# A change to a kernel

A Trainium2 kernel in raw Bass. Each change is traced through the code before it is run; then its result is given, and at the end why.

## The inputs

From the reference program:

~~~python
kernel_name = 'mk_metaformer_d1_conv_nchw1024_r2_1088f7'
~~~

The reference program's inputs, by name, type and shape:

~~~text
x: float32 [4, 512, 24, 24]
L0_conv_global_token: float32 [1, 1, 128]
L0_conv_in_proj_w: float32 [512, 128]
L0_conv_conv_w: float32 [256, 4]
L0_conv_conv_b: float32 [256]
L0_conv_x_proj_w: float32 [40, 256]
L0_conv_dt_proj_w: float32 [256, 8]
L0_conv_dt_proj_b: float32 [256]
L0_conv_A_log: float32 [256, 16]
L0_conv_D: float32 [256]
L0_conv_out_proj_w: float32 [128, 256]
L0_ffn_gate_w: float32 [8, 512]
L0_ffn_w1: float32 [8, 512, 1024]
L0_ffn_w2: float32 [8, 1024, 512]
L0_ffn_w3: float32 [8, 512, 1024]
L0_ffn_sw1: float32 [1, 512, 1024]
L0_ffn_sw2: float32 [1, 1024, 512]
L0_ffn_sw3: float32 [1, 512, 1024]
~~~

## The kernel

This version passes the check below. Parts that the changes do not touch are left out, as marked.

~~~python
import concourse.bass as bass
from concourse import mybir
from contextlib import ExitStack
def kernel_body(nc, x, token, in_w, conv_w, conv_b, xp_w, dtp_w, dtp_b,
                                     A_log, D_skip, out_w, gate_w, w1, w2, w3, sw1, sw2, sw3, out):
    fp32, bf16, i32 = mybir.dt.float32, mybir.dt.bfloat16, mybir.dt.int32
    ALU, ACT, AX = mybir.AluOpType, mybir.ActivationFunctionType, mybir.AxisListType
    ds = bass.ds
    P = 128
    B, C, H, W = x.shape
    R = 2
    RR = R * R
    PIX = H * W
    HALF = in_w.shape[0] // 2 // P
    NS = A_log.shape[1]
# ... lines 16 to 21 left out
    T = CP * RR
    NCH = B * JC
# ... lines 24 to 32 left out
    PH = 8
    WRING = 3
    BATCH = 3
# ... lines 36 to 46 left out
    NPH = NS // 2
# ... lines 48 to 57 left out
    with ctx:
        def sb(name, shape, dt=fp32):
            return ctx.enter_context(nc.sbuf_tensor(name, shape, dt))
        def sem(name):
            return ctx.enter_context(nc.semaphore(name))
# ... lines 63 to 112 left out
        yd = sb("yd", [P, HALF, T])
# ... lines 114 to 153 left out
        pair = [ctx.enter_context(nc.psum_tensor(f"pair{k}", [P, 2, 512], fp32)) for k in range(3)]
        single = [ctx.enter_context(nc.psum_tensor(f"single{k}", [P, 512], fp32)) for k in range(2)]
        bank = [pair[k // 2][:, k % 2, :] for k in range(6)] + [single[k][:, :] for k in range(2)]
        Yt, Dt = bank[0], pair[2]
# ... lines 158 to 172 left out
        e_w1 = [sem(f"e_piece_loaded{k}") for k in range(WRING)]
        e_w2 = [sem(f"e_batch_loaded{k}") for k in range(4)]
        e_ps = sem("e_piece_in_psum")
        e_h1, e_sil = sem("e_h1_copied"), sem("e_silu")
        e_act, e_y = sem("e_gated"), sem("e_y_added")
        f_mean, f_cen, f_sq, f_var, f_ln, f_rsq = (sem("f_" + n) for n in
                                                   "mean centred squared var ln rsqrt".split())
        f_st = sem("f_variance_copied")
        f_mc, b_mc = sem("f_mean_copied"), sem("b_mean_copied")
        f_y2 = sem("f_rsqrt_squared")
        f_nw = sem("f_newton_step")
        f_seq = sem("f_seq_written")
        f_hist = sem("f_hist_copied")
        f_ups, f_zps = sem("f_u_in_psum"), sem("f_z_in_psum")
        f_u, f_zc = sem("f_u_silu"), sem("f_z_copied")
        f_z = sem("f_z_silu")
        f_bcps, f_dtps = sem("f_bc_in_psum"), sem("f_dt_in_psum")
        f_hi, f_res, f_mid, f_lo = (sem("f_bc_" + n) for n in "hi residue mid lo".split())
        f_rank = sem("f_rank_copied")
        f_abs = sem("f_abs_relu")
        f_exp = sem("f_exp")
        f_ln1 = sem("f_ln1p")
        f_one, f_e1 = sem("f_one_plus"), sem("f_one_plus_less_1")
        f_dt1 = sem("f_dt_step")
        f_dt, f_dtu = sem("f_dt"), sem("f_dtu")
        m_B = sem("m_B_in_psum")
        m_dA = sem("m_dA")
        m_C = [sem("m_C_loaded" + str(r)) for r in range(2)]
        m_dts, m_dtus = sem("m_dt_stored"), sem("m_dtu_stored")
        m_dtR = [sem("m_dt_spread" + str(h)) for h in range(HALF)]
        m_dtuR = [sem("m_dtu_spread" + str(h)) for h in range(HALF)]
        f_cr, f_cst = sem("f_c_rows_copied"), sem("f_c_rows_stored")
        m_dBu0, m_dBu = sem("m_dBu_half0"), sem("m_dBu")
        m_h0, m_h = sem("m_h_half0_scanned"), sem("m_h_scanned")
# ... lines 207 to 212 stand in the diff
        b_st = sem("b_variance_copied")
        b_y2 = sem("b_rsqrt_squared")
        b_nw = sem("b_newton_step")
        b_xn = sem("b_normalised")
        b_tr, b_rows, b_lps, b_log = (sem("b_" + n) for n in
                                      "transposed rows_copied logits_in_psum logits".split())
        b_out = [sem("b_rows_stored0"), sem("b_rows_stored1")]
        r_ch = sem("routing_step")
        r_exp = sem("r_exp")
        r_ps = sem("r_counts_in_psum")
        r_cp = sem("r_counts_copied")
        r_done = sem("routed")
        r_place = sem("r_places_known")
        r_sc, r_tab, r_idx = sem("r_slots_scattered"), sem("r_slots_loaded"), sem("r_slot_tokens_cast")
        r_gix, r_aix = sem("r_gather_index"), sem("r_add_index")
        t_xps, t_xT = sem("t_x_transposed"), sem("t_xT_copied")
        t_h, t_silu, t_act = sem("t_h_in_psum"), sem("t_silu"), sem("t_act")
        t_aps, t_aT = sem("t_act_transposed"), sem("t_actT_copied")
        t_yps, t_y = sem("t_y_in_psum"), sem("t_y_copied")
        t_g = [sem("t_x_gathered0"), sem("t_x_gathered1")]
        t_add = [sem("t_y_added0"), sem("t_y_added1")]
        c_ld = [sem(f"c_sum_loaded{b}") for b in range(B)]
        c_ps, c_x = sem("c_transposed"), sem("c_added")
        c_out = sem("c_out_stored")
        u12 = u2[:, :, :].rearrange("p k t -> p (k t)")
        xin = [u12[:, k * C:(k + 1) * C] for k in range(2)]
        xT = [zz[:, k * C:(k + 1) * C].rearrange("p (r t) -> p r t", r=RR) for k in range(2)]
        sil = [XA[:, k * 512:(k + 1) * 512] for k in range(2)]
        act = [sp4[:, k * 512:(k + 1) * 512] for k in range(2)]
        actT = [sp4[:, (2 + k) * 512:(3 + k) * 512].rearrange("p (k t) -> p k t", k=4) for k in range(2)]
        yout = [sp4[:, (4 + k) * 512:(5 + k) * 512] for k in range(2)]
        ysum = [WALL[0:CP, b * JC * C:(b + 1) * JC * C].rearrange("p (j c) -> p j c", j=JC) for b in range(B)]
        rt = [WS0[0:CP, k * NCH * E:(k + 1) * NCH * E] for k in range(6)]
        cmp3 = WS0[0:CP, 1536:1536 + NCH * E * E]
# ... lines 247 to 266 left out
        def after(eng, s, count):
            if not (isinstance(count, int) and count <= 0):
                eng.wait_ge(s, count)
# ... lines 270 to 290 left out
        def _(sp):
# ... lines 292 to 338 left out
            def load_batch(n):
                first = BATCH * n % (3 * PH)
                sp.dma_start(wr2[:, n % 4, :, :, :].rearrange("p n k m -> p n (k m)"),
                             wsd[first:first + BATCH].rearrange("s p m -> p s m")).then_inc(e_w2[n % 4], 16)
# ... lines 343 to 367 left out
            def spread_dt(g, k, h):
                sp.wait_ge(m_dts, 16 * (HALF * g + h + 1))
                sp.sem_inc(s_sp_passed, 1)
                after(sp, m_dA, NS * (g - 1) + (h + 1) * NPH)
                spread_rows(dtR, k, 0, h, m_dtR[h])
            def spread_dtu(g, k, h):
                sp.wait_ge(m_dtus, 16 * (HALF * g + h + 1))
                sp.sem_inc(s_sp_passed, 1)
                after(sp, m_dBu, NS * (g - 1) + (h + 1) * NPH)
# ... lines 377 to 388 left out
            def batch(b, first, last):
                for j in range(JC):
                    g, k = b * JC + j, j % 2
                    front = not (last and j == JC - 1)
                    def weights(at):
                        for q in range(PH):
                            if FETCH_AT[j % GC][q] == at and not first and not (last and j == JC - 1 and q + WRING >= PH):
# ... lines 396 to 403 left out
                    if not (first and j < 3):
# ... lines 405 to 420 left out
                    if first and j < 4:
                        pieces_of_shared(j)
                    if first and 0 < j < 5:
                        zero_rows(5 * (j - 1), min(5 * j, TOK // P + 1))
                    if first and j == 4:
# ... lines 426 to 441 left out
            sp.wait_ge(m_y, NPH * NCH)
# ... lines 443 to 477 left out
        def _(pool):
# ... lines 479 to 509 left out
            def softplus_tail(n, g, k):
# ... lines 511 to 522 left out
                    pool.tensor_tensor(dt[:, h, :], dt[:, h, :], relx[:, h, :], ALU.add).then_inc(f_dt, 1)
                if n in (7, 8):
                    h = n - 7
                    if h == 0:
                        pool.wait_ge(f_dt, HALF * (g + 1))
                        pool.wait_ge(f_u, 2 * g + 2)
                    pool.tensor_tensor(dtu[:, h, :], dt[:, h, :], u[k][:, h, :], ALU.mult).then_inc(f_dtu, 1)
            def newton(g, stat, st_sem, y2_sem, nw_sem):
                pool.wait_ge(st_sem, g + 1)
                pool.wait_ge(y2_sem, g + 1)
                pool.tensor_tensor(stat[:, 3, :], stat[:, 3, :], stat[:, 0, :], ALU.mult).then_inc(nw_sem, 1)
                pool.wait_ge(nw_sem, 3 * g + 1)
                on_a_count()
                pool.tensor_scalar(stat[:, 3, :], stat[:, 3, :], -0.5, 1.5, ALU.mult, ALU.add).then_inc(nw_sem, 1)
                pool.wait_ge(nw_sem, 3 * g + 2)
                pool.tensor_tensor(stat[:, 3, :], stat[:, 3, :], stat[:, 2, :], ALU.mult).then_inc(nw_sem, 1)
            def history(g, k, start):
                after(pool, f_zps, 2 * (g - 1))
                if start:
                    on_a_count()
                    pool.tensor_copy(seq[k][:, 0:HIST], tokh[:, :]).then_inc(f_hist, 1)
                else:
                    pool.wait_ge(f_seq, g)
                    on_a_count()
                    pool.tensor_copy(seq[k][:, 0:HIST], seq[1 - k][:, T:T + HIST]).then_inc(f_hist, 1)
            def sequence(g, k):
                pool.wait_ge(f_nw, 3 * g + 3)
                after(pool, f_zps, 2 * (g - 1))
                pool.wait_ge(f_cen, g + 1)
                sview = seq[k][:, HIST:].rearrange("p (h a w e) -> p a e h w", h=HC, a=R, w=W)
                cview = cen.rearrange("p (a e) (h w) -> p a e h w", a=R, h=HC)
                rview = st[:, 3, :].rearrange("p (h w) -> p h w", h=HC).unsqueeze(1).to_broadcast([P, R, HC, W])
                for a in range(R):
                    done = pool.tensor_tensor(sview[:, a], cview[:, a], rview, ALU.mult)
                done.then_inc(f_seq, 1)
# ... lines 558 to 563 stand in the diff
                                   ALU.mult).then_inc(b_xn, 1)
            def centre(b, j, mean, mc_sem, copied, done, dst, free, count):
                pool.wait_ge(mc_sem, copied)
                after(pool, free, count)
                on_a_count()
                pool.tensor_tensor(dst, xchunk(b, j), mean[:, :].unsqueeze(1).to_broadcast([P, RR, CP]),
                                   ALU.subtract).then_inc(done, 1)
            def front_centre(g, b, j):
                centre(b, j, mcp, f_mc, g - 1, f_cen, cen, f_seq, g)
            def back_centre(g, b, j):
                pool.wait_ge(b_mc, g + 1)
                on_a_count()
                pool.tensor_tensor(xn(j), xchunk(b, j), mcp2[:, :].unsqueeze(1).to_broadcast([P, RR, CP]),
                                   ALU.subtract).then_inc(b_cen, 1)
            pool.wait_ge(s_in, 16 * 14)
            history(0, 0, True)
            newton(0, st, f_st, f_y2, f_nw)
            sequence(0, 0)
            history(1, 1, False)
            newton(1, st, f_st, f_y2, f_nw)
            sequence(1, 1)
            low_part(0, 0)
            front_centre(2, 0, 2)
            for n in range(NS):
                softplus_tail(n, 0, 0)
            def batch(b, first, last):
                for j in range(JC):
                    g, k = b * JC + j, j % 2
                    front = not (last and j == JC - 1)
# ... lines 593 to 598 stand in the diff
                        m = n % RING
                        pool.wait_ge(m_h, i + 1)
                        if n == 0:
                            pool.wait_ge(m_C[k], 16 * NQ * (b * (JC // 2) + j // 2 + 1))
                        after(pool, m_y, NPH * g + (n - RING) // 2 + 1)
                        pool.tensor_tensor(hC[m], hs[:, (NS * j + n) % HRING, :, :],
                                           Cs[k][:, n % NPH // 2, :].unsqueeze(1).to_broadcast([P, HALF, T]),
                                           ALU.mult).then_inc(m_hC, 1)
                        if front1 and n == 1:
                            newton(g + 2, st, f_st, f_y2, f_nw)
                        if front1 and n == 2:
                            history(g + 2, k, j == JC - 2)
# ... lines 611 to 616 stand in the diff
                            back_centre(g - 2, lb, lj)
                        if front0 and n == 10:
                            front_centre(g + 3, b if j < JC - 3 else b + 1, (j + 3) % JC)
                        if late and n == 14:
                            newton(g - 2, st2, b_st, b_y2, b_nw)
# ... lines 622 to 627 stand in the diff
            normalise(NCH - 2, JC - 2)
            back_centre(NCH - 1, B - 1, JC - 1)
            newton(NCH - 1, st2, b_st, b_y2, b_nw)
            normalise(NCH - 1, JC - 1)
            pool.wait_ge(r_place, 1)
            pool.wait_ge(s_slots, 16)
            for g in range(NCH):
                for s in range(2):
                    pool.indirect_dma_start(
                        out=slots, out_offset=bass.IndirectOffsetOnAxis(ap=dsti[:, s, g:g + 1], axis=0),
                        in_=pk[:, s, g, :], in_offset=None).then_inc(r_sc, 16)
            pool.wait_ge(r_sc, 16 * 2 * NCH)
            pool.dma_start(tab[:, :, :].rearrange("p t a -> p (t a)"), slots.rearrange("(p t) a -> p (t a)", p=P)).then_inc(r_tab, 16)
            pool.wait_ge(r_tab, 16)
            pool.tensor_copy(tabi[:, :], tab[:, :, 0]).then_inc(r_idx, 1)
            pool.wait_ge(r_idx, 1)
            pool.wait_ge(s_zero, 16 * 5)
            pool.wait_ge(m_du, HALF * NCH)
            pool.wait_ge(b_out[0], 16 * (NCH // 2))
            pool.wait_ge(b_out[1], 16 * (NCH // 2))
            def gather(t, k):
                if not (isinstance(t, int) and t < 2):
                    pool.wait_ge(t_xps, t - 1)
                on_a_count()
                pool.tensor_copy(gix[:, k:k + 1], tabi[:, ds(t, 1)]).then_inc(r_gix, 1)
                pool.wait_ge(r_gix, t + 1)
                on_a_count()
                pool.indirect_dma_start(out=xin[k], out_offset=None, in_=xrows,
                                        in_offset=bass.IndirectOffsetOnAxis(ap=gix[:, k:k + 1], axis=0)).then_inc(t_g[k], 16)
            def add_rows(t, k):
                after(pool, t_add[1 - k], (t + k) * 8)
                on_a_count()
                pool.tensor_copy(aix[:, k:k + 1], tabi[:, ds(t, 1)]).then_inc(r_aix, 1)
                pool.wait_ge(t_y, t + 1)
# ... lines 662 to 678 left out
        def _(sc):
# ... lines 680 to 692 left out
            def z_copy(g, r, h):
                sc.wait_ge(f_zps, 2 * g + h + 1)
                if h == 0:
                    after(sc, b_yd, 2 * (g - 1))
                nsc.activation(z[r][:, h, :], M1[:, 0:T], ACT.Copy).then_inc(f_zc, 1)
            def silu_z(g, r):
                sc.wait_ge(f_zc, 2 * g + 2)
                nsc.activation(z[r][:, :, :], z[r][:, :, :], ACT.Silu).then_inc(f_z, 1)
            def bc_hi(g, k):
                sc.wait_ge(f_bcps, g + 1)
                after(sc, m_B, NPH * (g - 1))
                after(sc, f_dtps, 2 * g)
                nsc.activation(dtr[:, :], M0[RK:RK + RANK, 0:T], ACT.Copy).then_inc(f_rank, 1)
                nsc.activation(S[k][:, :], M0[0:3 * BC, 0:T], ACT.Copy).then_inc(f_hi, 1)
                after(sc, f_cst, 16 * g)
                nsc.activation(bcrow[:, :], M0[0:BC, 0:T], ACT.Copy).then_inc(f_cr, 1)
            def bc_mid(g, k):
                sc.wait_ge(f_res, g + 1)
                nsc.activation(S[k][0:2 * BC, :], Rm[:, :], ACT.Copy).then_inc(f_mid, 1)
# ... lines 712 to 718 left out
            def exps(g):
                sc.wait_ge(f_abs, 2 * g + 2)
                after(sc, m_dts, 16 * HALF * g)
                after(sc, m_dtus, 16 * HALF * g)
                nsc.activation(expx[:, :, :], absx[:, :, :], ACT.Exp, scale=-1.0).then_inc(f_exp, 1)
                sc.wait_ge(f_exp, g + 1)
                nsc.activation(onex[:, :, :], expx[:, :, :], ACT.Identity, bias=1.0).then_inc(f_one, 1)
                nsc.preload_act_table_set("natural_log")
                nsc.activation(lnx[:, :, :], expx[:, :, :], ACT.Ln, bias=1.0).then_inc(f_ln1, 1)
                sc.wait_ge(f_one, g + 1)
                nsc.activation(onex[:, :, :], onex[:, :, :], ACT.Copy, bias=-1.0).then_inc(f_e1, 1)
                exp_and_ln()
            def square(g, cen_done, sq_done, src, dst, var_done):
                sc.wait_ge(cen_done, g + 1)
                after(sc, var_done, g)
                nsc.activation(dst, src, ACT.Square).then_inc(sq_done, 1)
            def rsqrt(g, stat, st_sem, ln_sem, rsq_sem, y2_sem, free, count):
                sc.wait_ge(st_sem, g + 1)
                nsc.activation(stat[:, 1, :], stat[:, 0, :], ACT.Ln).then_inc(ln_sem, 1)
                sc.wait_ge(ln_sem, g + 1)
                after(sc, free, count)
                nsc.activation(stat[:, 2, :], stat[:, 1, :], ACT.Exp, scale=-0.5).then_inc(rsq_sem, 1)
                sc.wait_ge(rsq_sem, g + 1)
                nsc.activation(stat[:, 3, :], stat[:, 2, :], ACT.Square).then_inc(y2_sem, 1)
            def front_rsqrt(g):
                rsqrt(g, st, f_st, f_ln, f_rsq, f_y2, f_seq, g)
            def back_rsqrt(g):
                rsqrt(g, st2, b_st, b_ln, b_rsq, b_y2, b_xn, g)
            def mean_copy(g, dst, ps, mean_sem, mc_sem, cen_sem):
                sc.wait_ge(mean_sem, g + 1)
                after(sc, cen_sem, g)
                nsc.activation(dst[:, :], ps, ACT.Copy).then_inc(mc_sem, 1)
            def out_copy(g, b, j):
                sc.wait_ge(b_ops, g + 1)
                ov = M0[:, 0:T].rearrange("p (h a w e) -> p a e h w", h=HC, a=R, w=W)
                for a in range(R):
# ... lines 755 to 760 stand in the diff
                nsc.activation(rows[:, :], ps[0:CP, :], ACT.Copy).then_inc(b_rows, 1)
            def logits(g, ps):
                sc.wait_ge(b_lps, g + 1)
                dst = Lg[:, g, :] if isinstance(g, int) else Lg[:, ds(g, 1), :].rearrange("p a e -> p (a e)")
                nsc.activation(dst, ps[0:CP, 0:E], ACT.Copy).then_inc(b_log, 1)
            def h1_copy(G, q, ps):
                sc.wait_ge(e_ps, 3 * PH * G + q + 1)
                nsc.activation(act8[:, q, :], ps, ACT.Copy).then_inc(e_h1, 1)
            def shared_silu(G):
                sc.wait_ge(e_h1, PH * (G + 1))
                nsc.activation(act8[:, :, :], act8[:, :, :], ACT.Silu).then_inc(e_sil, 1)
            def y_to_x(G, b, half, r, ps):
                sc.wait_ge(e_ps, 3 * PH * G + 2 * PH + 2 * r + 2)
                nsc.activation(xgroup(b, half, r), ps, ACT.Copy).then_inc(e_y, 1)
            def carry_pair(g, j, q):
                i = NS * g + 2 * q
                s = (NS * j + 2 * q) % HRING
                sc.wait_ge(m_h, i + 2)
                nsc.activation(carry[:, 2 * q:2 * q + 2, :], hs[:, s:s + 2, :, T - 1], ACT.Copy).then_inc(m_carry, 1)
            sc.wait_ge(s_setup, SETUP + 1)
            for h in range(HALF):
                nsc.activation(u[1][:, h, 0:1], M0[:, h:h + 1], ACT.Silu, bias=cb[:, h:h + 1])\
                   .then_inc(s_setup, 1)
            sc.wait_ge(s_setup, SETUP + 4)
            nsc.activation(S[1][:, 0:1], M0[0:3 * BC, 4:5], ACT.Copy)
            nsc.activation(dtr[:, 0:1], M0[RK:RK + RANK, 4:5], ACT.Copy).then_inc(s_setup, 1)
            sc.wait_ge(s_setup, SETUP + 6)
            nsc.activation(S[1][0:2 * BC, 0:1], Rm[:, 0:1], ACT.Copy).then_inc(s_setup, 1)
            sc.wait_ge(s_setup, SETUP + 9)
            for h in range(HALF):
                nsc.activation(absx[:, h, 0:1], M0[:, 12 + h:13 + h], ACT.Abs, bias=db[:, h:h + 1])
                nsc.activation(relx[:, h, 0:1], M0[:, 12 + h:13 + h], ACT.Relu, bias=db[:, h:h + 1])\
                   .then_inc(s_setup, 1)
            sc.wait_ge(s_setup, SETUP + 11)
# ... lines 795 to 813 left out
            def batch(b, first, last):
                for j in range(JC):
# ... lines 816 to 819 left out
                    late = not (first and j < 2)
                    behind = not (first and j == 0)
                    late3 = not (first and j < 3)
                    bb, bj = (b if j else b - 1), (j - 1) % JC
                    lj = (j - 2) % JC
                    for n in range(NS):
                        i = NS * g + n
                        h, q, c = n // NPH, n % NPH // 2, 2 * (n % 2)
                        if q == 0 and c == 0:
                            sc.wait_ge(m_dtR[h], 16 * NQ * (g + 1))
                        after(sc, m_h, i - AHEAD + 1)
                        for e in range(2):
                            a = nsc.activation(dA[(NS * j + n) % AHEAD][:, e, :], dtR[:, h * NQ + c + e, :], ACT.Exp,
                                               scale=AnR[:, c + e, h, q:q + 1])
                        a.then_inc(m_dA, 1)
                        if n % 2 == 0:
                            if n >= HRING:
                                carry_pair(g, j, (n - HRING) // 2)
                            elif not (first and j == 0):
                                carry_pair(g - 1, (j - 1) % JC, (n + NS - HRING) // 2)
                        if front1 and n == 1:
                            square(g + 2, f_cen, f_sq, cen, sq, f_var)
                        if not first:
                            G, phase = group_of(b, j), j % GC
                            for q in range(PH):
                                if phase == H1_OUT[q] // NS and n == H1_OUT[q] % NS:
                                    h1_copy(G, q, E1)
                        if n == 2:
                            if front:
                                silu_u(g + 1, 1 - k)
                            silu_z(g, k)
                            if not first and j % GC == 1:
                                shared_silu(group_of(b, j))
                            exp_and_ln()
                        if front and n == 4:
                            bc_hi(g + 1, 1 - k)
                        if front and n == 5:
# ... lines 857 to 862 stand in the diff
                            abs_relu(g + 1, 0)
                            exps(g + 1)
                        if front and n == 8:
                            bc_mid(g + 1, 1 - k)
                        if front and n == 12:
                            z_copy(g + 1, (j + 1) % 2, 0)
                        if front and n == 14:
                            z_copy(g + 1, (j + 1) % 2, 1)
                        if n == 10:
                            if late:
                                sc.wait_ge(b_mean, g - 1)
                            if late3:
                                logits(g - 3, M1)
                            if late:
                                mean_copy(g - 2, mcp2, M1[:, STAT:STAT + CP], b_mean, b_mc, b_cen)
                        if late and n == 14:
                            square(g - 2, b_cen, b_sq, xn(lj), sq2, b_var)
                        if n == 11:
                            if behind:
                                out_copy(g - 1, bb, bj)
                            if front0:
                                mean_copy(g + 3, mcp, M0[:, STAT:STAT + CP], f_mean, f_mc, f_cen)
                        if late3 and n == 3:
# ... lines 886 to 891 stand in the diff
            mean_copy(NCH - 2, mcp2, bank[5][:, STAT:STAT + CP], b_mean, b_mc, b_cen)
            h1_copy(L0, 0, EE[0])
            out_copy(NCH - 1, B - 1, JC - 1)
            square(NCH - 2, b_cen, b_sq, xn(JC - 2), sq2, b_var)
            h1_copy(L0, 1, EE[1])
            mean_copy(NCH - 1, mcp2, M0[:, STAT:STAT + CP], b_mean, b_mc, b_cen)
            back_rsqrt(NCH - 2)
            rows_copy(NCH - 3, 1, bank[4])
            h1_copy(L0, 2, EE[0])
            square(NCH - 1, b_cen, b_sq, xn(JC - 1), sq2, b_var)
            h1_copy(L0, 3, EE[1])
            h1_copy(L0, 4, EE[0])
            back_rsqrt(NCH - 1)
            h1_copy(L0, 5, EE[1])
            rows_copy(NCH - 2, 0, bank[5])
            logits(NCH - 2, bank[0])
            h1_copy(L0, 6, EE[0])
            h1_copy(L0, 7, EE[1])
            logits(NCH - 1, M0)
            rows_copy(NCH - 1, 1, bank[4])
            sc.wait_ge(r_ch, 2)
            nsc.activation(rt[1], rt[0], ACT.Exp).then_inc(r_exp, 1)
            shared_silu(L0)
            for r in range(RR):
                y_to_x(L0, B - 1, 0, r, EE[r % 2])
            for q in range(PH):
                h1_copy(L1, q, EE[q % 2])
            shared_silu(L1)
            for r in range(RR):
                y_to_x(L1, B - 1, 1, r, EE[r % 2])
            def xT_copy(t, k):
                sc.wait_ge(t_xps, t + 1)
                nsc.activation(xT[k].rearrange("p r t -> p (r t)"), bank[4][:, :], ACT.Copy).then_inc(t_xT, 1)
            def silu(t, q):
                sc.wait_ge(t_h, 2 * t + q + 1)
# ... lines 927 to 929 left out
            def y_copy(t, k):
# ... lines 931 to 933 left out
                nsc.activation(yout[k], bank[7][:, :], ACT.Copy).then_inc(t_y, 1)
            def tile(t, k, behind=True, ahead=True):
# ... lines 936 to 939 left out
                if behind:
                    y_copy(t - 1, 1 - k)
            sc.wait_ge(b_yd, 2 * NCH)
            sc.wait_ge(m_dtus, 16 * HALF * NCH)
            xT_copy(0, 0)
            tile(0, 0, behind=False)
# ... lines 946 to 954 left out
        def _(v):
            nv = nc.vector
            v.wait_ge(s_setup, 1)
            nv.tensor_scalar(An[:, :, :], An[:, :, :], -1.0, None, ALU.mult).then_inc(s_setup, 1)
            for h in range(HALF):
                for tap in range(TAPS):
                    last = nv.tensor_scalar(wsc[h][:, tap, :], in_raw[:, h, :], cw[:, h, tap:tap + 1], None, ALU.mult)
# ... lines 962 to 964 left out
            for h in range(HALF):
                dg = nv.tensor_scalar(Dg[:, h, :], ident[:, :], Dk[:, h:h + 1], None, ALU.mult)
# ... lines 967 to 981 left out
            v.wait_ge(s_setup, SETUP + 13)
            nv.scalar_tensor_tensor(out=onex[:, :, 0], in0=onex[:, :, 0], scalar=-1.0, in1=expx[:, :, 0],
                                    op0=ALU.add, op1=ALU.subtract).then_inc(s_setup, 1)
            v.wait_ge(s_setup, SETUP + 14)
            nv.tensor_tensor(lnx[:, :, 0], lnx[:, :, 0], onex[:, :, 0], ALU.subtract).then_inc(s_setup, 1)
            v.wait_ge(s_setup, SETUP + 15)
            nv.tensor_tensor(lnx[:, :, 0], lnx[:, :, 0], relx[:, :, 0], ALU.add).then_inc(s_setup, 1)
            v.wait_ge(s_setup, SETUP + 16)
            nv.tensor_tensor(lnx[:, :, 0], lnx[:, :, 0], u[1][:, :, 0], ALU.mult).then_inc(s_setup, 1)
            v.wait_ge(s_setup, SETUP + 18)
            nv.tensor_copy(du0[:, :, :].rearrange("p c h -> p (c h)"), M0[:, 32:32 + NQ * HALF]).then_inc(s_setup, 1)
            v.wait_ge(s_setup, SETUP + 19)
            h0v = h0[:, :, :].rearrange("p (h q s) e -> p h q s e", h=HALF, q=NQ)
            for h in range(HALF):
                for c in range(NQ):
                    last = nv.tensor_scalar(h0v[:, h, :, c // 2, c % 2], M0[:, 16:16 + NQ], du0[:, c, h:h + 1], None, ALU.mult)
            last.then_inc(s_setup, 1)
            def variance(g, stat, var_sem, st_sem, nw_sem, ps, eps):
                v.wait_ge(var_sem, g + 1)
                after(v, nw_sem, 3 * g)
                nv.tensor_scalar(stat[:, 0, :], ps, eps, None, ALU.add).then_inc(st_sem, 1)
            def front_variance(g, ps):
                variance(g, st, f_var, f_st, f_nw, ps, EPS_C)
            def back_variance(g, ps):
                variance(g, st2, b_var, b_st, b_nw, ps, EPS_T)
            def centre(g, b, j, mean_sem, done, dst, ps, free, count):
                v.wait_ge(mean_sem, g + 1)
                after(v, free, count)
                nv.tensor_tensor(dst, xchunk(b, j), ps.unsqueeze(1).to_broadcast([P, RR, CP]),
                                 ALU.subtract).then_inc(done, 1)
            def residue(g, k):
                v.wait_ge(f_hi, g + 1)
                v.wait_ge(f_cr, g + 1)
                v.wait_ge(f_rank, g + 1)
# ... lines 1016 to 1026 stand in the diff
                nv.tensor_tensor(act8[:, q, :], act8[:, q, :], ps, ALU.mult).then_inc(e_act, 1)
            v.wait_ge(s_setup, TOKEN_DONE)
            v.wait_ge(s_x0, 16)
            for g in range(2):
                centre(g, 0, g, f_mean, f_cen, cen, bank[g][:, 0:CP], f_seq, g)
                front_variance(g, bank[2 + g][:, 0:CP])
            v.wait_ge(s_w2, 16)
            for r in range(RR):
                last = nv.tensor_copy(w2p[:, r * IK * P:(r + 1) * IK * P].rearrange("p (k m) -> p k m", k=IK),
                                      hs_all[:, 0:IK * C].rearrange("p (k m r) -> p r k m", k=IK, r=RR)[:, r, :, :])
            last.then_inc(s_w2p, 1)
            residue(0, 0)
            v.wait_ge(s_x, 16 * (B - 1))
            def batch(b, first, last):
                for j in range(JC):
                    g, k = b * JC + j, j % 2
                    front = not (last and j == JC - 1)
                    front1 = not (last and j >= JC - 2)
                    front0 = not (last and j >= JC - 3)
                    late = not (first and j < 2)
                    behind = not (first and j == 0)
                    bb, bj = (b if j else b - 1), (j - 1) % JC
                    for n in range(NS):
                        i = NS * g + n
                        m = (NS * j + n) % HRING
                        h, ph, c = n // NPH, n // 2, 2 * (n % 2)
                        Bq = Bb[ph % 2]
                        stat = Bq[:, STAT:STAT + CP]
                        if n % 2 == 0:
                            v.wait_ge(m_B, NPH * g + ph + 1)
                        if front1 and n == 0:
                            front_variance(g + 2, stat)
                        if late and n == 14:
                            back_variance(g - 2, stat)
                        if n % NPH == 0:
                            v.wait_ge(m_dtuR[h], 16 * NQ * (g + 1))
                        dBu = (Dt[:, 0, 0:T], Dt[:, 1, 0:T])
                        after(v, m_h0, i)
                        nv.tensor_tensor(dBu[0], dtuR[:, h * NQ + c, :], Bq[:, 0:T], ALU.mult).then_inc(m_dBu0, 1)
                        after(v, m_h, i)
# ... lines 1067 to 1076 stand in the diff
                            r = Y_OUT.index(n)
                            v.wait_ge(e_ps, 3 * PH * group_of(b, j) + 2 * PH + 2 * r + 2)
                            xv = xgroup(b - 1, j // GC, r)
                            nv.tensor_tensor(xv, xv, E1, ALU.add).then_inc(e_y, 1)
                        v.wait_ge(m_dA, i + 1)
                        after(v, m_hC, i - HRING + 1)
                        after(v, m_carry, NPAIR * g + (n - HRING) // 2 + 1)
                        for e in range(2):
                            init = (h0 if j == 0 else carry)[:, n, e:e + 1]
                            v.wait_ge((m_dBu0, m_dBu)[e], i + 1)
                            scan = nv.tensor_tensor_scan(hs[:, m, e, :], dA[(NS * j + n) % AHEAD][:, e, :],
# ... lines 1088 to 1094 stand in the diff
            def link(ins):
                step[0] += 1
                ins.then_inc(r_ch, 1)
                v.wait_ge(r_ch, step[0])
            Lv = Lg[:, :, :]
            ge, eg = "p (g e) -> p g e", "p (e g) -> p e g"
            q0, q1, q2, q3, q4, q5 = rt
            def g3(t):
                return t.rearrange(ge, e=E)
            def wide(t):
                return t.unsqueeze(2).to_broadcast([CP, NCH, E])
            mx = small[:, 0, 0:NCH]
            c4 = cmp3.rearrange("p (g e f) -> p g e f", e=E, f=E)
            q4i = smalli2[:, :]
            til, end, base, one8 = (small[:, a, 0:E] for a in range(1, 5))
            def softmax_and_greater():
                v.wait_ge(b_log, NCH)
                link(nv.reduce_max(mx, Lv, AX.X))
                link(nv.tensor_tensor(g3(q0), Lv, wide(mx), ALU.subtract))
                v.wait_ge(r_exp, 1)
                link(nv.reduce_sum(mx, g3(q1), AX.X))
                link(nv.reciprocal(mx, mx))
                link(nv.tensor_tensor(g3(q1), g3(q1), wide(mx), ALU.mult))
                for e in range(E):
                    s_e = g3(q1)[:, :, e:e + 1].to_broadcast([CP, NCH, E])
                    link(nv.tensor_tensor(c4[:, :, e, :], g3(q1), s_e, ALU.is_gt))
                    if e % 2 == 1 and e > 3:
                        shared_gate(LGRP, e // 2 - 2, EE[e // 2 % 2])
                link(nv.reduce_sum(g3(q2), c4, AX.X))
            def choose():
                for e in range(E):
                    s_e = g3(q1)[:, :, e:e + 1].to_broadcast([CP, NCH, E])
                    link(nv.tensor_tensor(c4[:, :, e, :], g3(q1), s_e, ALU.is_equal))
                    link(nv.tensor_tensor(c4[:, :, e, :], c4[:, :, e, :],
                                          low[:, e, :].unsqueeze(1).to_broadcast([CP, NCH, E]), ALU.mult))
# ... lines 1130 to 1134 left out
            def weights_of_the_two():
                for s in range(2):
                    link(nv.tensor_scalar(q4, q2, float(s), None, ALU.is_equal))
                    link(nv.tensor_tensor(q4, q4, q1, ALU.mult))
# ... lines 1139 to 1142 left out
                for s in range(2):
                    link(nv.tensor_tensor(pk[:, s, :, 1], pk[:, s, :, 1], mx, ALU.mult))
# ... lines 1145 to 1150 left out
            def places():
                link(nv.memset(q4, 1.0))
                link(nv.memset(q4.rearrange(eg, e=E)[:, :, 0:1], 0.0))
                link(nv.tensor_tensor_scan(q5, q4, q0, 0.0, ALU.mult, ALU.add))
# ... lines 1155 to 1159 left out
                link(nv.tensor_tensor_scan(end, one8, til, 0.0, ALU.mult, ALU.add))
                link(nv.tensor_tensor(base, end, til, ALU.subtract))
                link(nv.tensor_scalar(base, base, float(P), None, ALU.mult))
# ... lines 1163 to 1167 left out
                for s in range(2):
                    link(nv.tensor_scalar(q4, q2, float(s), None, ALU.is_equal))
                    link(nv.tensor_tensor(q4, q4, q0, ALU.mult))
# ... lines 1171 to 1173 left out
                    link(nv.tensor_scalar(mx, mx, float(RTT), None, ALU.mult))
                    link(nv.scalar_tensor_tensor(out=dsti[:, s, :], in0=q4i, scalar=-float(P * RTT - 1), in1=mx,
                                                 op0=ALU.mult, op1=ALU.add))
                nv.memset(small[:, 7, :], 0.0).then_inc(r_place, 1)
                link(nv.tensor_scalar(endt[:, :], end[0:1, :], 1.0, None, ALU.add))
            def tables():
# ... lines 1180 to 1186 left out
                link(nv.tensor_scalar(twait[:, :], tset[:, :], 48.0, None, ALU.mult))
                link(nv.tensor_scalar(toff[:, :], tset[:, :], 1, None, ALU.bitwise_and))
                link(nv.tensor_scalar(toff[:, :], toff[:, :], float(SETW), None, ALU.mult))
                nv.memset(small[:, 7, 0:1], 0.0).then_inc(t_yps, 1)
                nv.memset(small[:, 7, 1:2], 0.0).then_inc(r_done, 1)
            def gate(t, q):
# ... lines 1193 to 1195 left out
                nv.scalar_tensor_tensor(out=act[q], in0=sil[q], scalar=tab[:, ds(t, 1), 1], in1=bank[2 + q][:, :],
                                        op0=ALU.mult, op1=ALU.mult).then_inc(t_act, 1)
# ... lines 1198 to 1226 left out
        def _(pe):
# ... lines 1228 to 1310 left out
            def out_product(g, b, j):
                pe.wait_ge(b_yd, 2 * (g + 1))
                after(pe, b_x, g)
                ov = M0[:, 0:T].rearrange("p (h a w e) -> p a h w e", h=HC, a=R, w=W)
                for h in range(HALF):
                    mm(M0[:, 0:T], Wo[:, h, :], yd[:, h, :], start=(h == 0), stop=False)
# ... lines 1317 to 1319 left out
                last.then_inc(b_ops, 1)
# ... lines 1321 to 1384 left out
                        pe.wait_ge(e_act, PH * G + q - 1)
                    up_piece(w, half, EE[q % 2])
                else:
                    if q == 0:
                        pe.wait_ge(e_act, PH * G + 7)
                    elif q == 1:
                        pe.wait_ge(e_act, PH * G + 8)
                    elif q % 2 == 0 and q > 2:
                        pe.wait_ge(e_y, RR * G + q // 2 - 1)
                    down_piece(w, half, q, EE[q // 2 % 2], B - 1)
            pe.wait_ge(s_setup, TOKEN_DONE)
            pe.wait_ge(s_x0, 16)
            for g in range(2):
                mean_of(xchunk(0, g), f_mean, bank[g][:, 0:CP])
            mean_of(xchunk(0, 2), f_mean, bank[4][:, 0:CP])
            for g in range(2):
                pe.wait_ge(f_sq, g + 1)
                mean_of(sq, f_var, bank[2 + g][:, 0:CP])
                if g == 0:
                    for two in range(2):
                        u_first(0, 0, two)
                    for two in range(2):
                        u_second(0, 0, two)
            projections(0, 0)
            dt_product(0, 1)
            dt_product(0, 0)
            z_first(0, 0)
            z_second(0, 0)
            for two in range(2):
                u_first(1, 1, two)
            for two in range(2):
                u_second(1, 1, two)
            def spread(g, j, p):
                mm(Bb[p % 2][:, 0:T], sel[:, p % NQ, :], S[j % 2][:, :], start=True, stop=True).then_inc(m_B, 1)
# ... lines 1419 to 1425 stand in the diff
                    last = mm(Yt[c * DS:(c + 1) * DS, 0:T], fold[:, :], hC[(n - 1 + c // 2) % RING][:, c % 2, :],
                              start=False, stop=(q == NQ - 1), tile_position=(0, c * DS))
                last.then_inc(m_y, 1)
            pe.wait_ge(f_st, 2)
            pe.wait_ge(f_sq, 3)
            mean_of(sq, f_var, Bb[0][:, STAT:STAT + CP])
            pe.wait_ge(s_x, 16 * (B - 1))
            pe.wait_ge(f_lo, 1)
            for p in range(2):
                spread(0, 0, p)
            projections(1, 1)
            def batch(b, first, last):
                for j in range(JC):
                    g, k = b * JC + j, j % 2
                    front = not (last and j == JC - 1)
                    front1 = not (last and j >= JC - 2)
                    front0 = not (last and j >= JC - 3)
                    late = not (first and j < 2)
                    behind = not (first and j == 0)
                    late3 = not (first and j < 3)
                    lb, lj = (b if j >= 2 else b - 1), (j - 2) % JC
                    bb, bj = (b if j else b - 1), (j - 1) % JC
                    for n in range(NS):
                        ph = n // 2
                        stat = Bb[ph % 2][:, STAT:STAT + CP]
                        pe.wait_ge(m_dBu, NS * g + n + 1)
                        if late and n == 11:
                            pe.wait_ge(b_sq, g - 1)
                            mean_of(sq2, b_var, stat)
                        if n % 2 == 1:
                            if ph < NPH - 2:
                                spread(g, j, ph + 2)
                            elif front:
                                if ph == NPH - 2:
                                    pe.wait_ge(f_lo, g + 2)
                                spread(g + 1, j + 1, ph + 2 - NPH)
                            if n >= 3:
                                add_pair(g, k, n - 2)
                            elif behind:
# ... lines 1465 to 1495 left out
                        if n == 5 and behind:
# ... lines 1497 to 1504 left out
                        for q in range(PH):
                            if not first and PIECE_AT[j % GC][q] == n:
                                piece(group_of(b, j), b - 1, j // GC, j % GC, q)
                        for q in range(PH):
                            if PIECE_AT[(j + 1) % GC][q] == n - NS:
                                if j == JC - 1 and not last:
                                    piece(group_of(b + 1, 0), b, 0, 0, q)
                                elif j < JC - 1 and not first:
# ... lines 1513 to 1591 left out
            def tile(t, k, behind=True, ahead=True):
# ... lines 1593 to 1595 left out
                if behind:
# ... lines 1597 to 1615 left out
            tile(0, 0, behind=False)
# ... lines 1617 to 1653 left out
~~~

## The check

Each version is built for the chip and then run in the instruction-level simulator with its race detector on. The run must end, and the outputs must be finite and agree with the reference within bounds. A version can fail by a data race, a semaphore race, a deadlock, NaN or inf, wrong values, a read of memory that it has not written, or a refusal by the build. The simulator fills memory that was never written with NaN and refuses most reads of bytes that still belong to an earlier tile.

## Change 1, to the kernel above

~~~diff
--- before.py
+++ after.py
@@ -207,6 +207,7 @@
         m_hC, m_carry = sem("m_hC"), sem("m_carry_pair_copied")
         m_du = sem("m_D_u_added")
         m_y = sem("m_y_added")
+        b_yc = sem("b_y_copied")
         b_yd, b_ops, b_x = (sem("b_" + n) for n in "gated out_in_psum residual".split())
         b_mean, b_cen, b_sq, b_var, b_ln, b_rsq = (sem("b_" + n) for n in
                                                    "mean centred squared var ln rsqrt".split())
@@ -558,6 +559,10 @@
             def low_part(g, k):
                 pool.wait_ge(f_mid, g + 1)
                 pool.tensor_tensor(S[k][0:BC, :], Rm[0:BC, :], S[k][0:BC, :], ALU.subtract).then_inc(f_lo, 1)
+            def gate_y(g, k, h):
+                pool.wait_ge(b_yc, HALF * g + h + 1)
+                pool.wait_ge(f_z, g + 1)
+                pool.tensor_tensor(yd[:, h, :], yd[:, h, :], z[k][:, h, :], ALU.mult).then_inc(b_yd, 1)
             def normalise(g, j):
                 pool.wait_ge(b_nw, 3 * g + 3)
                 pool.tensor_tensor(xn(j), xn(j), st2[:, 3, :].unsqueeze(1).to_broadcast([P, RR, CP]),
@@ -593,6 +598,7 @@
                     front1 = not (last and j >= JC - 2)
                     front0 = not (last and j >= JC - 3)
                     late = not (first and j < 2)
+                    behind = not (first and j == 0)
                     lb, lj = (b if j >= 2 else b - 1), (j - 2) % JC
                     for n in range(NS):
                         i = NS * g + n
@@ -611,6 +617,10 @@
                             sequence(g + 2, k)
                         if front and n == 9:
                             low_part(g + 1, 1 - k)
+                        if n == 11:
+                            gate_y(g, k, 0)
+                        if behind and n == 3:
+                            gate_y(g - 1, 1 - k, 1)
                         if front:
                             softplus_tail(n, g + 1, 1 - k)
                         if late and n == 6:
@@ -622,6 +632,7 @@
                         if late and n == 15:
                             normalise(g - 2, lj)
             batches(pool, batch)
+            gate_y(NCH - 1, 1, 1)
             pool.wait_ge(m_h, NS * NCH)
             back_centre(NCH - 2, B - 1, JC - 2)
             newton(NCH - 2, st2, b_st, b_y2, b_nw)
@@ -755,6 +766,10 @@
                     xv = X[:, ds(b * RR + a * R, R), j * CP:(j + 1) * CP].rearrange("p e (h w) -> p e h w", h=HC)
                     done = nsc.activation(xv, ov[:, a], ACT.Copy)
                 done.then_inc(b_x, 1)
+            def y_half_copy(g, h):
+                sc.wait_ge(m_y, NPH * g + (h + 1) * (NPH // 2))
+                after(sc, b_ops, g)
+                nsc.activation(yd[:, h, :], Yt[:, 0:T], ACT.Copy).then_inc(b_yc, 1)
             def rows_copy(g, k, ps):
                 sc.wait_ge(b_tr, g + 1)
                 after(sc, b_out[1 - k], (g + k) * 8)
@@ -857,6 +872,10 @@
                             abs_relu(g + 1, 1)
                         if front1 and n == 6:
                             front_rsqrt(g + 2)
+                        if behind and n == 7:
+                            y_half_copy(g - 1, 1)
+                        if n == 15:
+                            y_half_copy(g, 0)
                         if late3 and n == 7:
                             rows_copy(g - 3, 1 - k, M1)
                         if front and n == 7:
@@ -886,6 +905,7 @@
                             back_rsqrt(g - 3)
             batches(sc, batch)
             L0, L1 = LGRP, LGRP + 1
+            y_half_copy(NCH - 1, 1)
             back_rsqrt(NCH - 3)
             sc.wait_ge(b_mean, NCH - 1)
             logits(NCH - 3, bank[5])
@@ -1016,11 +1036,6 @@
                 after(v, f_mid, g)
                 after(v, f_lo, g)
                 nv.tensor_tensor(Rm[:, :], M0[0:2 * BC, 0:T], S[k][0:2 * BC, :], ALU.subtract).then_inc(f_res, 1)
-            def gate_y(g, r, h):
-                v.wait_ge(m_y, NPH * g + (h + 1) * (NPH // 2))
-                v.wait_ge(f_z, g + 1)
-                after(v, b_ops, g)
-                nv.tensor_tensor(yd[:, h, :], Yt[:, 0:T], z[r][:, h, :], ALU.mult).then_inc(b_yd, 1)
             def shared_gate(G, q, ps):
                 v.wait_ge(e_sil, G + 1)
                 v.wait_ge(e_ps, 3 * PH * G + PH + q + 1)
@@ -1067,10 +1082,6 @@
                         nv.tensor_tensor(dBu[1], dtuR[:, h * NQ + c + 1, :], Bq[:, 0:T], ALU.mult).then_inc(m_dBu, 1)
                         if front and n == 1:
                             residue(g + 1, 1 - k)
-                        if behind and n == 3:
-                            gate_y(g - 1, 1 - k, 1)
-                        if n == 11:
-                            gate_y(g, k, 0)
                         if not first and j % GC == 1 and n in GATED_AT:
                             shared_gate(group_of(b, j), GATED_AT.index(n), E1)
                         if not first and j % GC == 2 and n in Y_OUT:
@@ -1088,7 +1099,6 @@
                                                          dBu[e], init, ALU.mult, ALU.add)
                             scan.then_inc((m_h0, m_h)[e], 1)
             batches(v, batch)
-            gate_y(NCH - 1, 1, 1)
             back_variance(NCH - 2, M1[:, 0:CP])
             back_variance(NCH - 1, bank[2][:, 0:CP])
             step = [0]
@@ -1419,7 +1429,7 @@
             def add_pair(g, k, n):
                 h, q = n // NPH, n % NPH // 2
                 if q == 0:
-                    after(pe, b_yd, HALF * g + h)
+                    after(pe, b_yc, HALF * g + h)
                     mm(Yt[:, 0:T], Dg[:, h, :], u[k][:, h, :], start=True, stop=False).then_inc(m_du, 1)
                 pe.wait_ge(m_hC, NS * g + n + 1)
                 for c in range(NQ):
~~~

### Trace

**Step 1. Diff hunks in order.**
- New semaphore `b_yc`.
- Pool gets `gate_y`: waits `b_yc` and `f_z`, multiplies `yd[:, h, :]` by `z[k]` in place, increments `b_yd`.
- Pool batch defines `behind`.
- Pool calls `gate_y(g, k, 0)` at n=11 and `gate_y(g-1, 1-k, 1)` at n=3.
- Pool tail calls `gate_y(NCH-1, 1, 1)`.
- ScalarE gets `y_half_copy`: waits `m_y`, `b_ops`, copies `Yt` (bank 0) to `yd`, increments `b_yc`.
- ScalarE calls it at n=7 for (g-1, 1) and at n=15 for (g, 0).
- ScalarE tail calls `y_half_copy(NCH-1, 1)` first.
- VectorE loses its `gate_y` (waits `m_y`, `f_z`, `b_ops`), two loop calls and the tail call.
- PE `add_pair` waits `b_yc` instead of `b_yd` at q=0.

**Step 2. Legality.** `nsc.activation(yd[:, h, :], Yt[:, 0:T], ACT.Copy)` reads PSUM and writes fp32 SBUF. The Pool multiply has `yd` and `z` as operands, both in SBUF, so the Trainium skill's PSUM page, which bars GpSimd from PSUM, is respected. `[P, T]` shapes match. One semaphore is added; the printed list is below the 256 on the core, of which some are reserved.

**Step 3. Counts of `b_yc`.** ScalarE order is (0,0) at g=0 n=15, (0,1) at g=1 n=7, (1,0) at g=1 n=15. Values are 1, 2, 3. Pool waits `2g+h+1`: 1, 2, 3. PE waits `2g+h`: none for the first half, 1 before half (0,1), 2 before (1,0). With `NS` = 16, implied by n=15 and `NPH = NS // 2`, `m_y` for (g,0) is 8g+4 and for (g,1) is 8g+8. Last: (NCH-1,1) gives 2·NCH. One engine increments each of `b_yc` and `b_yd`, so no count has two sources.

**Step 4. Can PE overwrite `Yt` during the copy?** After `m_y` reaches 8g+4 the next write to `Yt` is the q=0 `Dg` product, behind `after(pe, b_yc, HALF * g + h)`. The increment rides on the copy itself and fires at its completion. In the loop, bank 0 is protected against both overwrite and collision by that line.

**Step 5. `yd` hazards.** The copy for chunk g waits `b_ops` ≥ g, which `out_product(g-1)` raises with its last product, after reading both halves. `out_product` itself waits `b_yd` ≥ 2g, so Pool's in-place write of the old half has landed too. The new multiply waits for this half's `b_yc`. Copy, multiply, product, next copy is one chain for each half.

**Step 6. `z` hazards.** Pool waits `f_z` ≥ g+1 from `silu_z(g)`. The overwriter `z_copy(g+1, (j+1) % 2, 0)` waits `b_yd` ≥ 2g, meaning both gates of g-1 are complete on Pool. At j=0 the gate uses `z[1]`, and chunk g-1 had j odd, so the slot is right. In the tail, k=1 fits an odd last j, and `xT_copy` over `zz` follows `sc.wait_ge(b_yd, 2 * NCH)`.

**Step 7. Does the late placement stall in a cycle at n=3?** PE n=3 calls `add_pair(g, k, 1)` with q=0 and waits `b_yc` ≥ 2g, made by ScalarE at n=7. ScalarE n=7 first waits `m_h` ≥ 16g+8-AHEAD. `residue(g+1)` on VectorE before scan 1 waits `f_hi` from ScalarE n=4, so AHEAD is at least 4, and scan 3 is the most n=7 can need. Scan 3 needs, among other things, `m_B` for pair 1, spread in the previous chunk; `dA` 3, already issued; and an older `m_hC`. PE's spread at n=3 comes before its `add_pair`, so VectorE is not starved. `m_y` ≥ 8g comes from the previous chunk's last pair, on the `elif behind` branch whose body is not printed.

**Step 8. What does ScalarE need from PE between n=4 and n=7?** `bc_hi(g+1)` needs `f_bcps`; `projections(1, 1)` runs before the loop, so this product is a chunk early. `abs_relu(g+1, 1)` comes before n=6 and presumably needs the dt product; that helper and the PE slot of the product are left out. If that slot were behind PE's n=3 `add_pair`, there would be a cycle. No printed line shows such a slot. The other half's `abs_relu(g+1, 0)` stands after the new copy at n=7, so it cannot block it.

**Step 9. Pool at n=3.** Pool waits for ScalarE n=7. At n=1 Pool's `newton(g+2)` already waits `f_y2` from `front_rsqrt(g+2)` at ScalarE n=6, so the added reach is one step. ScalarE's n=7 copy needs nothing from Pool beyond `m_hC` for its scans, and `hC` 3 is issued before the gate. `f_seq` ≥ g+2 for the rsqrt belongs to the previous chunk.

**Step 10. The n=11 and n=15 pair.** PE n=11 calls `add_pair(g, k, 9)`, h=1, q=0, and waits for ScalarE n=15. Before that it issues `spread(g, j, 7)`, so `m_B` = 8g+8 and VectorE has all spreads for n=14 and 15. `b_var` for `back_variance` at n=14 is also issued earlier in PE's n=11. For late chunks PE already waits there on `b_sq` from `square(g-2)` at ScalarE n=14, placed after `z_copy(g+1, ..., 1)`. So every PE result ScalarE needs through that square is issued before PE blocks; the new reach is only the rest of n=14 and n=15. ScalarE n=15 needs scan 15-AHEAD, at most 11. The copy needs `m_y` = 8g+4 from pair 7, added at PE n=9. An `h1_copy` at n=15, or a shared gate at n≤11, needing a piece from PE n≥11 would close a cycle; `H1_OUT`, `GATED_AT` and `PIECE_AT` are not printed.

**Step 11. Pool at n=11.** `hC` 11 is issued before the gate, so `m_hC` = 16g+12, which passes VectorE's ring wait for scan 11 at any ring size of at least 1. ScalarE n=14 needs `b_cen` from Pool n=6, already passed, and n=12 needs `b_yd` 2g from Pool n=3. The links all point backwards.

**Step 12. First chunks.** g=0 has `behind` false, so no gate at n=3 and no wait for `b_yc` 0. At n=15 `after(sc, b_ops, 0)` emits nothing. `yd` is written by the copy before its first gated read.

**Step 13. Waits removed from VectorE.** `m_y`, `f_z` and `b_ops` go. Its loop writes `hs`, PSUM pair 2, `Rm`, `st`, `st2`, `act8` and `xgroup`; the ring uses `m_hC` and `m_carry`, and residue its own `f_mid`, `f_lo`. In the tail `softmax_and_greater` waits `b_log` ≥ NCH, downstream of all output products.

**Step 14. Tail.** ScalarE's first tail action waits `m_y` = 8·NCH. Pool's gate needs that copy. PE's order before its last pair is not printed; the earlier version's VectorE tail began with the same `m_y` wait, but ScalarE's later tail steps now stand behind it. No printed line makes the last pair wait on them.

**Step 15. Weighing.** Data ordering closes on every printed path, and the fp32 product is the same. The riskiest new access is ScalarE's read of `Yt` against PE's next start product, closed by `after(pe, b_yc, HALF * g + h)`. The remaining risk is a deadlock through unprinted PE slots for the dt product or expert pieces. The forecast is a pass.

Verdict before the run: it passes the check (chance of passing: 70 in 100).

### Result

The version deadlocked.

~~~text
DeadlockException: Deadlock detected!
simulate(): machine quiescent with 22 timeline(s) still parked — deadlock:
  Core 0: PE waits for PL, PL waits for ACT, ACT waits for PE.
  The program has branches, so an instruction said to be still to come may never run.
  Core 0: PE is stuck at I-16285 (Matmult, kernel.py:1436): m_hC (Sem174) is 383 and must be >= 384. PL I-4158 (TensorTensor, kernel.py:610) would add 1, but comes 5 instructions after I-4150, where PL is stuck.
  Core 0: PL is stuck at I-4150 (TensorTensor, kernel.py:534): b_rsqrt_squared (Sem189) is 21 and must be >= 22. ACT I-7701 (Activation, kernel.py:753) would add 1, but comes 5 instructions after I-7693, where ACT is stuck; 2 more instructions would add to it.
  Core 0: ACT is stuck at I-7693 (EventSemaphore, just before kernel.py:772): m_y_added (Sem177) is 191 and must be >= 192. PE I-16288 (Matmult, kernel.py:1436) would add 1, but comes 3 instructions after I-16285, where PE is stuck.
  Core 0: DVE is stuck at I-12218 (EventSemaphore, just before kernel.py:1
~~~

## Trying a fix

The message closes a ring in the last chunk. 192 = NPH * NCH with NPH = 8, so NCH is 24 and the last g is 23. ACT stands in the tail's `y_half_copy(NCH - 1, 1)` for `m_y` 192. PE's final pair needs `m_hC` 384; Pool has made 383, through n=14. Pool's `newton(g - 2, ...)` at n=14 precedes its n=15 product and wants `b_y2` 22, the square in `back_rsqrt(21)`, which is `back_rsqrt(NCH - 3)`. The change put the copy just before that call. Step 14 missed this link. Inside the loop `back_rsqrt` at n=3 precedes the half-1 copy at n=7; only the tail reverses them. The repair must issue that rsqrt before the copy, but keep the copy before the later `b_mean` wait and the rest of the tail.

~~~diff
--- before.py
+++ after.py
@@ -906,6 +906,6 @@
             batches(sc, batch)
             L0, L1 = LGRP, LGRP + 1
+            back_rsqrt(NCH - 3)
             y_half_copy(NCH - 1, 1)
-            back_rsqrt(NCH - 3)
             sc.wait_ge(b_mean, NCH - 1)
             logits(NCH - 3, bank[5])
~~~

`back_rsqrt(21)` needs `b_st` 22 from VectorE's n=14, whose variance PE issues at n=11, and `b_xn` 21 from Pool's previous chunk; neither needs the last pair. Pool then reaches n=15, PE ends `m_y` at 192, and the copy and final gate follow. Counts and data are unchanged. A race or a further wait in PE's unprinted tail could have been hidden, but the loop itself already ran to its last step, so a pass is likely. Chance of passing: 88 in 100.

The patched version passed the check.

The pass confirms that the swap removes the cycle and that no other failure was hidden behind it; nothing was run on a chip. It cures the fault and gives up no part of the change. "the loop itself already ran to its last step" is too strong: ScalarE had left its loop, but Pool was still at n=14 of the last chunk. That the copy "must" precede the `b_mean` wait rests on PE's left-out tail order; `out_copy(NCH - 1, B - 1, JC - 1)` does need it earlier.

## Why change 1 failed

The deciding rule comes from the code: each engine takes its steps in program order, so a wait at the head of ScalarE's tail holds back whatever Pool's loop still needs from that tail. Before the change that tail began with `back_rsqrt(NCH - 3)`, and VectorE waited for the last pair. A chip would hang too (not run): the Trainium skill's page on debugging hangs lists unsatisfiable semaphore waits as a cause.

The trace in hindsight. Step 14 went wrong: "No printed line makes the last pair wait on them." Printed lines do, through Pool's n=15 product and the back `newton` at n=14. The step looked at the PE's unprinted order and never asked which ScalarE tail step Pool's loop still needed.

Step 11's "The links all point backwards" holds for the links it lists, those of Pool's gate at n=11, but not for Pool's loop as a whole. Pool's `newton(g - 2)` at n=14 of chunk g needs `back_rsqrt(g - 2)`, which ScalarE issues at n=3 of chunk g+1. The tail must reproduce that forward link. Step 9 followed the front `newton`, and no step followed the back one. Its claim that the n=7 copy "needs nothing from Pool beyond `m_hC` for its scans" is false. The copy's `m_y` wait needs Pool's n=15 product of chunk g-1, which stands behind that back `newton`, and its `b_ops` wait needs `b_yd` from Pool's earlier gates.

The comparison in step 14 with VectorE's old `m_y` wait was true but misled: no `back_rsqrt` stood behind that tail call. Step 15 placed the remaining deadlock risk only in unprinted PE slots; the patched version left those untouched and passed.

To carry over. When a blocking step is added at the head of an engine's tail after a software-pipelined loop, list what the other engines' last loop trips still need from that tail. Every such item that the new step's own wait depends on, directly or through other engines, must be issued before the new step. The order inside the loop shows which items to look at.
